# A change to a kernel

A Trainium2 kernel in raw Bass. Each change is traced through the code before it is run; then its result is given, and at the end why.

## The inputs

The reference program's inputs, by name, type and shape:

~~~text
x: float32 [64, 32, 256]
itok_B_1_198: int32 [64]
itok_B_0_6: int32 [64]
itok_Bx257_0_4111: int32 [64, 257]
itok_B_37_3939: int32 [64]
itok_B_0_3: int32 [64]
L0_cond_weights: float32 [200, 32, 32]
L0_ffn_W1: float32 [1024, 256]
L0_ffn_W2: float32 [256, 1024]
L0_ffn_W3: float32 [1024, 256]
L1_cond_W: float32 [256, 256]
L1_cond_A: float32 [8, 16, 256]
L1_cond_Bm: float32 [8, 256, 16]
L1_cond_scalings: float32 [8]
L1_ffn_gate: float32 [256, 32]
L1_ffn_gate_up_proj: float32 [32, 256, 192]
L1_ffn_down_proj: float32 [32, 96, 256]
L2_cond_Wq: float32 [256, 256]
L2_cond_Wk: float32 [128, 256]
L2_cond_Wv: float32 [128, 256]
L2_cond_Wo: float32 [256, 256]
L2_cond_q_norm_scale: float32 [32]
L2_cond_k_norm_scale: float32 [32]
L2_cond_k_blocks: float32 [4112, 4, 16, 32]
L2_cond_v_blocks: float32 [4112, 4, 16, 32]
L2_ffn_Wr: float32 [256, 1]
L2_ffn_br: float32 [1]
L2_ffn_W1: float32 [256, 1024]
L2_ffn_b1: float32 [1024]
L2_ffn_W2: float32 [1024, 256]
L2_ffn_b2: float32 [256]
L3_cond_W_base: float32 [256, 256]
L3_cond_Wt: float32 [256, 256]
L3_cond_A: float32 [4, 16, 256]
L3_cond_B_w: float32 [4, 256, 16]
L3_cond_Wp: float32 [256, 256]
L3_cond_scaling: float32 [4]
L3_ffn_gate_w: float32 [8, 256]
L3_ffn_w1: float32 [8, 352, 256]
L3_ffn_w2: float32 [8, 256, 176]
L3_ffn_shared_gate_up_w: float32 [1408, 256]
L3_ffn_shared_down_w: float32 [256, 704]
L3_ffn_shared_gate_w: float32 [1, 256]
~~~

## The kernel

This version passes the check below. Parts that the changes do not touch are left out, as marked.

~~~python
from contextlib import ExitStack
import numpy as np
import concourse.bass as bass
from concourse import mybir
ALU = mybir.AluOpType
ACT = mybir.ActivationFunctionType
F32 = mybir.dt.float32
BF16 = mybir.dt.bfloat16
FR = mybir.dt.float32r
I32 = mybir.dt.int32
X = mybir.AxisListType.X
P = 128
B, S, D = 64, 32, 256
T = B * S
KD = D // P
NT = T // P
CH = 512
NCH = T // CH
TPC = CH // P
BPT, BPC = P // S, CH // S
H0 = 1024
E1, K1, F1 = 32, 4, 96
E3, K3, F3, FS = 8, 2, 176, 704
R = 16
G, GS, HD = 4, 2, 32
BLOCK, WINDOW, NBLK, NROWS = 16, 128, 257, 4112
WB = WINDOW // BLOCK + S // BLOCK + 1
WK = WB * BLOCK
NEWB = S // BLOCK + 1
SEGS = NEWB * B
WG = 8
WGR = WG * WB
ROW = BLOCK * 2 * G * HD
KW = G * HD
SEL = 4
H2 = 1024
EPS = 1e-6
FAR = float(2 ** 17)
MASKED = -1e30
def pieces(total):
    return [min(P, total - a) for a in range(0, total, P)]
class Moe:
    def __init__(self, experts, chosen, shared, rank, total, step0, chunk0, acc0, piece0, split_down, high0):
        self.E, self.K, self.Z = experts, chosen, rank
        self.EW = experts + shared
        self.RW = self.EW + self.EW % 2
        self.shared = shared
        self.total = total
        self.widths = pieces(total)
        self.M = len(self.widths)
        self.step0, self.chunk0, self.acc0, self.piece0 = step0, chunk0, acc0, piece0
        self.split_down, self.high0 = split_down, high0
        self.links = 18 if shared else 16
M0 = H0 // P
SLOTS = 3
# ... lines 56 to 59 left out
TAIL_LINKS = 17
O_CREDIT = 16
MAGIC = 1.5 * 2 ** 23
TWO_PI_HI = 6.28125
TWO_PI_LO = float(2 * np.pi - 6.28125)
def constants():
# ... lines 66 to 72 left out
    seg_j, seg_b = np.repeat(np.arange(NEWB), B), np.tile(np.arange(B), NEWB)
    c = np.arange(WK)
    sel_t, sel_b = np.repeat(np.arange(TPC), BPT * SEL), np.tile(np.repeat(np.arange(BPT), SEL), TPC)
    def rows(x):
        return np.broadcast_to(np.asarray(x, np.float32).reshape(1, -1), (P, np.size(x)))
    late = {
# ... lines 79 to 87 left out
        "rank": rows(np.tile(np.arange(SEL), TPC * BPT)),
# ... lines 89 to 103 left out
    def sels(L, owner):
        x = np.zeros((P, L.M * P), np.float32)
        for j in range(3):
            x[j * L.EW + owner, np.arange(L.total)] = 1
        return x
# ... lines 109 to 115 left out
    def pack(d):
        at, out, o = {}, [], 0
        for name, x in d.items():
            x = np.asarray(x, np.float32).reshape(P, -1)
            at[name] = (o, x.shape[1])
            o += x.shape[1]
            out.append(x)
        return at, np.ascontiguousarray(np.concatenate(out, axis=1))
    return pack(late), pack(first), pack(cast)
class Chain:
    def __init__(self, eng, sem, base=0):
        self.eng, self.sem, self.base, self.n = eng, sem, base, 0
    def link(self, ins):
        self.n += 1
        ins.then_inc(self.sem, 1)
        self.eng.wait_ge(self.sem, self.base + self.n)
def build(nc, a):
    (late_at, _), (first_at, _), (cast_at, _) = constants()
    with ExitStack() as ctx:
        base = {}
        def sb(name, shape, dt=F32):
            base[name] = -(-nc.sbuf_base // 32) * 32
            return ctx.enter_context(nc.sbuf_tensor(name, shape, dt))
        def rounded(name, host, word, shape):
            assert word % 8 == 0
            return nc.alloc_sbuf_tensor_at(name, [P] + shape, FR, offset=base[host] + 4 * word).ap()
        def sem(name):
            return ctx.enter_context(nc.semaphore(name))
        ps = ctx.enter_context(nc.psum_tensor("ps", [P, 8, 512], F32))
        newblk = nc.dram_tensor("newblk", (SEGS, ROW), F32).ap()
        tab_d = nc.dram_tensor("tab_d", (B, WB), F32).ap()
        dest_d = nc.dram_tensor("dest_d", (B, NEWB * BLOCK), F32).ap()
        tok_d = nc.dram_tensor("tok_d", (B, S), I32).ap()
        xT = sb("xT", [P, KD, T])
        yT = sb("yT", [P, KD, T])
        qT = yT
        big = sb("big", [P, 2 * KD * N3 + L3.M * D])
        l1_gate = big[:, 0:KD * N1].rearrange("p (k n) -> p k n", k=KD)
# ... lines 154 to 156 left out
        l3_down = big[:, 2 * KD * N3:].rearrange("p (m n) -> p m n", n=D)
        stage = big[:, 0:2 * ROW].rearrange("p (j n) -> p j n", j=2)
        rest = big[:, 2 * ROW:]
        early = sb("early", [P, 12288])
        l0_w1 = early[:, 0:2048].rearrange("p (k n) -> p k n", k=KD)
        l0_w3 = early[:, 2048:4096].rearrange("p (k n) -> p k n", k=KD)
        l0_down = early[:, 4096:6144].rearrange("p (m n) -> p m n", n=D)
        w2mix = early[:, 6144:8192].rearrange("p (c n) -> p c n", n=D)
        xrows = early[:, 8192:12288].rearrange("p (i n) -> p i n", n=D)
        l1_down = early[:, 6144:12288].rearrange("p (m n) -> p m n", n=D)
        kvw = early[:, 0:ROW].rearrange("p (o n) -> p o n", o=BLOCK)
        halves = [early[:, ROW:2 * ROW], big[:, 2 * KD * N3:2 * KD * N3 + ROW]]
        kv2 = [x[:, j * (ROW // 2):(j + 1) * (ROW // 2)].rearrange("p (h b n) -> p h b n", h=2, b=BPT)
               for x in halves for j in range(2)]
        scr = early[:, 2 * ROW:3 * ROW]
        qkn = scr[:, 0:1536]
        sqr = scr[:, 1536:3072]
        kvrow = scr[:, 3072:4096].rearrange("p (t n) -> p t n", t=TPC)
        KTs = scr[:, 0:352].rearrange("p (s n) -> p s n", s=2)
        Pex = scr[:, 352:1056].rearrange("p (s h n) -> p s h n", s=2, h=2)
        Pn = scr[:, 1056:1760].rearrange("p (s h n) -> p s h n", s=2, h=2)
        PTs = scr[:, 1760:2784].rearrange("p (s h n) -> p s h n", s=2, h=2)
        Qbd = scr[:, 3072:4096].rearrange("p (s b n) -> p s b n", s=2, b=2)
        acol = scr[:, 2784:2800].rearrange("p (a s h) -> p a s h", a=4, s=2)
        mid = sb("mid", [P, 6144])
        F = {n: mid[:, 3072 + o:3072 + o + w] for n, (o, w) in first_at.items()}
        first_n = sum(w for _, w in first_at.values())
        assert 3072 + first_n <= 6144
        seen = mid[:, 0:3072]
        wqkv = mid[:, 0:1024].rearrange("p (k n) -> p k n", k=KD)
        wo = mid[:, 1024:1536].rearrange("p (g n) -> p g n", g=GS)
        w21 = mid[:, 1536:3584].rearrange("p (k n) -> p k n", k=KD)
        w22 = mid[:, 3584:5632].rearrange("p (m n) -> p m n", n=D)
# ... lines 190 to 201 left out
        C = {n: late[:, o:o + w] for n, (o, w) in late_at.items()}
        ident = C["ident"]
        identb = sb("identb", [P, P], BF16)
        tselb = sb("tselb", [P, BPT, P], BF16)
        selb = sb("selb", [P, L1.M * P], BF16)
        maskb = sb("maskb", [P, NT * WK], BF16)
        cosb = sb("cosb", [P, NT, HD // 2])
        sinb = sb("sinb", [P, NT, HD // 2])
        gain = sb("gain", [P, (G * GS + G) * HD])
        wr = sb("wr", [P, D])
        b21 = sb("b21", [P, H2 // P])
# ... lines 213 to 216 left out
        small3 = sb("small3", [P, KD, D + L3.RW])
        work = sb("work", [P, 2560])
        silu = work[:, 0:1536].rearrange("p (s n) -> p s n", s=SLOTS)
        hid = [work[:, 1536:2048], work[:, 2048:2560], mid[:, 4096:4608]]
        hidh = [rounded("hidh0", "work", 1536, [CH]), rounded("hidh1", "work", 2048, [CH]),
                rounded("hidh2", "mid", 4096, [CH])]
# ... lines 223 to 227 left out
        ycur = sb("ycur", [P, KD, CH])
# ... lines 229 to 253 left out
        kcol = sb("kcol", [P, 2, TPC * 12])
# ... lines 255 to 274 left out
        tok_i = sb("tok_i", [P, NT], I32)
        seg_i = sb("seg_i", [P, 2], I32)
        cur_i = sb("cur_i", [P, 3 * TPC], I32)
# ... lines 278 to 290 left out
        def split_matmul(out, weights, rows, start, stop):
            (wh, wl), (xh, xl) = weights, rows
            for n, (w, x) in enumerate(((wh, xh), (wh, xl), (wl, xh))):
                last = nc.tensor.matmul(out, w, x, start=start and n == 0,
                                        stop=stop and n == 2)
            return last
        def pe_gate_up(m, w, gate, up, ylow=ylow1):
            cols = slice(m * P, m * P + w)
            for bank, weights in ((m % 2, gate), (2 + m % 2, up)):
                for k in range(KD):
                    last = split_matmul(ps[0:w, bank, :], [x[:, cols] for x in weights[k]],
                                        (yhigh[:, k, :], ylow[:, k, :]), k == 0, k == KD - 1)
            last.then_inc(s["gu_ready"], 1)
        def pe_down(pe, m, w, down, split, step, last_m, high=hidh):
            pe.wait_ge(s["hid_ready"], step + m + 1)
            for d in range(KD):
                cols = slice(d * P, (d + 1) * P)
                if not split:
                    last = nc.tensor.matmul(ps[:, 6 + d, :], down[0:w, m, cols], hid[m % SLOTS][0:w, :],
                                            start=(m == 0), stop=(m == last_m))
                else:
                    last = split_matmul(ps[:, 6 + d, :], [x[0:w, m, cols] for x in down],
                                        (high[m % SLOTS][0:w, :], hidl[0:w, m % SLOTS, :]), m == 0, m == last_m)
            if m == last_m:
                last.then_inc(s["acc_ready"], 1)
        def act_high(act, m, w, step, high=hidh):
            act.wait_ge(s["hfull_ready"], step + m + 1)
            nc.scalar.activation(high[m % SLOTS][0:w, :], silu[0:w, m % SLOTS, :], ACT.Copy)\
                .then_inc(s["hhigh_ready"], 1)
        def dve_low(dve, m, w, step, high=hidh):
            dve.wait_ge(s["hhigh_ready"], step + m + 1)
            nc.vector.tensor_tensor(hidl[0:w, m % SLOTS, :], silu[0:w, m % SLOTS, :], high[m % SLOTS][0:w, :],
                                    ALU.subtract).then_inc(s["hid_ready"], 1)
        def act_silu(act, m, w, step):
            act.wait_ge(s["gu_ready"], step + m + 1)
            nc.scalar.activation(silu[0:w, m % SLOTS, :], ps[0:w, m % 2, :], ACT.Silu).then_inc(s["silu_ready"], 1)
        def dve_residual(dve, tc, acc0):
            dve.wait_ge(s["acc_ready"], tc + acc0 + 1)
            for d in range(KD):
                cols = xT[:, d, bass.ds(tc * CH, CH)]
                last = nc.vector.tensor_tensor(cols, ps[:, 6 + d, :], cols, ALU.add)
            last.then_inc(s["acc_used"], 1)
        def moe_pe(pe, L, tc, wbase, wa, wb, gate, up, down):
            step, n, piece = tc * L.M + L.step0, tc + L.chunk0, tc * L.M + L.piece0
# ... lines 335 to 355 left out
            def spread(m):
                w = L.widths[m]
                nc.tensor.matmul(ps[0:w, 4 + m % 2, :], selb[0:3 * L.EW, m * P:m * P + w], partsT[0:3 * L.EW, :],
                                 start=True, stop=True).then_inc(s["w_ready"], 1)
            high = hidh3 if L.shared else hidh
            for m in range(L.M):
# ... lines 362 to 364 left out
                if m == 1:
# ... lines 366 to 373 left out
                    spread(1)
                    pe.wait_ge(s["acc_used"], tc + L.acc0)
                if m >= 2:
                    if L.split_down:
# ... lines 378 to 384 left out
        def moe_act(act, L, tc):
            step, n = tc * L.M + L.step0, tc + L.chunk0
            act.wait_ge(s["y_ready"], n + 1)
            for d in range(KD):
                last = nc.scalar.activation(yhigh[:, d, :], ps[:, 2 + d, :], ACT.Copy)
            last.then_inc(s["ycur_ready"], 1)
            act.wait_ge(s["shifted"], n + 1)
            last = nc.scalar.activation(rt[1][:, 0:TPC * L.E], rt[0][:, 0:TPC * L.E], ACT.Exp)
            if L.shared:
                last = nc.scalar.activation(rcol[:, 3, :], rcol[:, 4, :], ACT.Exp, scale=-1.0)
            last.then_inc(s["exp_ready"], 1)
            act_silu(act, 0, L.widths[0], step)
            act_silu(act, 1, L.widths[1], step)
            act.wait_ge(s["partsT_ready"], n + 1)
            nc.scalar.activation(partsT[0:3 * L.EW, :], ps[:, 5, :].bitcast(BF16)[0:3 * L.EW, 0:CH],
                                 ACT.Copy).then_inc(s["partsT_used"], 1)
            for m in range(2, L.M):
                if L.split_down:
                    for h in range(0 if m == 2 else m - 1, m):
                        act_high(act, h, L.widths[h], tc * L.M + L.high0, hidh3)
                act_silu(act, m, L.widths[m], step)
            if L.split_down:
                act_high(act, L.M - 1, L.widths[-1], tc * L.M + L.high0, hidh3)
        def moe_dve(dve, L, li, tc, chain_sem):
# ... lines 409 to 421 left out
            E, EW = L.E, L.EW
            flat = TPC * E
            def tiles(x, e=E):
                return x[:, 0:TPC * e].rearrange("p (t e) -> p t e", t=TPC)
            def over(col, e=E):
                return col.broadcast_to([P, TPC, e])
# ... lines 428 to 430 left out
            nc.vector.sem_inc(s["passed"], 1)
# ... lines 432 to 478 left out
        rows16 = newblk.rearrange("s (o n) -> (s o) n", n=2 * KW)
        SC = 1.0 / 16.0
        block = ctx.enter_context(nc.Block())
        @block.sync
        def _(sp):
# ... lines 484 to 490 left out
            sp.dma_start(early[:, 0:4096], a["w13"]).then_inc(s["w0"], 16)
            sp.dma_start(xT[:, :, :], a["xT"]).then_inc(s["x"], 16)
            for dst, name in ((small1, "small1"), (b1s, "b1"), (small3, "small3"), (adapt_i, "adapt"),
                              (adapt_s, "adapt_s")):
# ... lines 495 to 511 left out
            with nc.allow_non_contiguous_dma(reason="2048 words"):
                sp.dma_start(tok_i[:, :], tok_d.rearrange("(i b) t -> (b t) i", b=BPT)).then_inc(s["tokld"], 16)
            sp.wait_ge(s["seggot"], 32)
            sp.dma_start(newblk[0:P, :], stage[:, 0, :]).then_inc(s["segst"], 16)
            sp.dma_start(newblk[P:SEGS, :], stage[0:B, 1, :]).then_inc(s["segst"], 16)
            sp.wait_ge(s["segst"], 32)
            sp.wait_ge(s["tokst"], 1)
            sp.dma_start(l1_gate, a["gate1"]).then_inc(s["big1"], 16)
            sp.dma_start(l1_up, a["up1"]).then_inc(s["big1"], 16)
            sp.wait_ge(s["acc_used"], NCH)
            sp.dma_start(l1_down, a["down1"]).then_inc(s["down1"], 16)
            sp.wait_ge(s["acc_used"], 2 * NCH)
            sp.dma_start(mid[:, 0:1024], a["l2w"][:, 0:1024]).then_inc(s["wqkv"], 16)
            k0 = first_at["key"][0]
            assert first_at["keyless"][0] == k0 + WK
            sp.dma_start(early[:, 7168:7168 + 2 * WK], a["first"][:, k0:k0 + 2 * WK]).then_inc(s["keys"], 16)
            sp.dma_start(mid[:, 1024:5632], a["l2w"][:, 1024:5632]).then_inc(s["l2w"], 16)
            sp.dma_start(big[:, 0:2 * KD * N3], a["gu3"]).then_inc(s["big3"], 16)
            with sp.Fori(0, NCH) as tc:
                for t in range(TPC):
                    slot = t % 2
                    sp.wait_ge(s["gnew0" if slot == 0 else "gnew1"], (tc * 2 + t // 2 + 1) * 16)
                    nc.sync.sem_inc(s["passed"], 1)
                    sp.wait_ge(s["o_ps"], tc * BPC + (O_CREDIT - BPC + BPT * (t + 1)))
                    for q in range(BPT):
                        for h, (i0, i1) in enumerate(((0, 6), (6, WB))):
                            sp.dma_start(kv2[t][0:(i1 - i0) * BLOCK, h, q, :],
                                         kvw[slot * 64 + q * WB + i0:slot * 64 + q * WB + i1, :, :])\
                                .then_inc(s["shuf0" if slot == 0 else "shuf1"], 16)
            sp.wait_ge(s["acc_used"], 3 * NCH)
            sp.dma_start(raw3, a["raw3"]).then_inc(s["raw3"], 16)
            sp.dma_start(l3_down, a["down3"]).then_inc(s["big3"], 16)
            with sp.Fori(0, NCH) as tc:
                sp.wait_ge(s["acc_used"], tc + 3 * NCH + 1)
                sp.dma_start(a["out"][:, :, bass.ds(tc * CH, CH)], xT[:, :, bass.ds(tc * CH, CH)])\
                    .then_inc(s["s_out"], 16)
            sp.wait_ge(s["s_out"], 16 * NCH)
        @block.gpsimd
        def _(pool):
            def gather(out, src, idx, signal, **kw):
                nc.gpsimd.indirect_dma_start(
                    out=out, out_offset=None, in_=src, in_offset=bass.IndirectOffsetOnAxis(ap=idx, axis=0), **kw
                ).then_inc(signal, 16)
            nc.gpsimd.memset(work[:, 0:2048], 0.0).then_inc(s["wzero"], 1)
            pool.wait_ge(s["condx"], 1)
            for i in range(NT):
                gather(wrows[:, i, :], a["cond_w"], cond_x[:, i:i + 1], s["wrows"])
            o1, o2 = cast_at["identb"][0], cast_at["sel1"][0]
            pool.dma_start(identb[:, :], a["cast"][:, o1:o1 + P]).then_inc(s["castb"], 16)
            pool.dma_start(tselb[:, :, :], a["cast"][:, o1 + P:o2].rearrange("p (q n) -> p q n", q=BPT))\
                .then_inc(s["castb"], 16)
            pool.dma_start(selb[:, :], a["cast"][:, o2:o2 + L1.M * P]).then_inc(s["castb"], 16)
            pool.wait_ge(s["condidx"], 1)
            gather(stage[:, 0, :], a["cache"], seg_i[:, 0:1], s["seggot"])
            gather(stage[0:B, 1, :], a["cache"], seg_i[0:B, 1:2], s["seggot"])
            pool.wait_ge(s["segst"], 32)
            pool.wait_ge(s["tokld"], 32)
            with pool.Fori(0, NCH) as tc:
                nc.gpsimd.tensor_copy(cur_i[:, 0:TPC], tok_i[:, bass.ds(tc * TPC, TPC)]).then_inc(s["curidx"], 1)
                pool.wait_ge(s["curidx"], tc + 1)
                pool.wait_ge(s["roped"], tc + 1)
                pool.wait_ge(s["v_ready"], tc + 1)
                nc.gpsimd.sem_inc(s["passed"], 1)
                for t in range(TPC):
                    nc.gpsimd.indirect_dma_start(
                        out=rows16, out_offset=bass.IndirectOffsetOnAxis(ap=cur_i[:, t:t + 1], axis=0),
                        in_=kvrow[:, t, :], in_offset=None, bounds_check=SEGS * BLOCK - 1, oob_is_err=False,
                    ).then_inc(s["scattered"], 16)
                pool.wait_ge(s["scattered"], (tc + 1) * (16 * TPC))
                nc.gpsimd.sem_inc(s["passed"], 1)
            pool.wait_ge(s["scattered"], 16 * NT)
            pool.wait_ge(s["masked"], 1)
            pool.wait_ge(s["qkv_end"], 1)
            nc.gpsimd.memset(Qbd, 0.0).then_inc(s["qzero"], 1)
            pool.wait_ge(s["qzero"], 1)
            o3 = cast_at["sel3"][0]
            pool.dma_start(selb[:, 0:L3.M * P], a["cast"][:, o3:o3 + L3.M * P]).then_inc(s["sel3"], 16)
            def old_blocks(t):
                slot = t % 2
                gather(early[slot * 64:slot * 64 + BPT * WB, 0:ROW], a["cache"], cur_i[0:BPT * WB, 4 + t:5 + t],
                       s["gold0" if slot == 0 else "gold1"])
            def new_blocks(tc, t):
                slot = t % 2
                pool.wait_ge(s["gold0" if slot == 0 else "gold1"], (tc * 2 + t // 2 + 1) * 16)
                nc.gpsimd.sem_inc(s["passed"], 1)
                gather(early[slot * 64:slot * 64 + BPT * WB, 0:ROW], newblk, cur_i[0:BPT * WB, 8 + t:9 + t],
                       s["gnew0" if slot == 0 else "gnew1"], bounds_check=SEGS - 1, oob_is_err=False)
            with pool.Fori(0, NCH) as tc:
                nc.gpsimd.tensor_copy(cur_i[0:BPT * WB, 4:8], win_i[:, bass.ds(tc * TPC, TPC)])
                nc.gpsimd.tensor_copy(cur_i[0:BPT * WB, 8:12], new_i[:, bass.ds(tc * TPC, TPC)])\
                    .then_inc(s["curidx2"], 1)
                pool.wait_ge(s["curidx2"], tc + 1)
                nc.gpsimd.sem_inc(s["passed"], 1)
                for t in range(TPC):
                    if t >= 2:
                        pool.wait_ge(s["shuf0" if t % 2 == 0 else "shuf1"], (tc * 2 + t // 2) * (16 * 2 * BPT))
                        nc.gpsimd.sem_inc(s["passed"], 1)
                    old_blocks(t)
                    if t >= 1:
                        new_blocks(tc, t - 1)
                new_blocks(tc, TPC - 1)
                pool.wait_ge(s["shuf0"], (tc * 2 + 2) * (16 * 2 * BPT))
                pool.wait_ge(s["shuf1"], (tc * 2 + 2) * (16 * 2 * BPT))
                nc.gpsimd.sem_inc(s["passed"], 1)
        @block.scalar
        def _(act):
# ... lines 618 to 620 left out
            for g in range(0, 8, 2):
                act.wait_ge(s["y0"], g + 1)
                nc.scalar.activation(yT[:, g % 2, (g // 2) * CH:(g // 2 + 1) * CH], ps[:, g, :], ACT.Copy)\
                    .then_inc(s["y0s"], 1)
            act.wait_ge(s["y0"], 8)
            act.wait_ge(s["w0"], 16)
            nc.scalar.activation(l0_high, early[:, 0:4096], ACT.Copy).then_inc(s["w0h"], 1)
            act.wait_ge(s["had"], 1)
            nc.scalar.activation(l0_down2[0], ps[:, 0:4, :].rearrange("p c (m n) -> p (c m) n", n=D), ACT.Copy).then_inc(s["down0"], 1)
            with act.Fori(0, NCH) as tc:
                act.wait_ge(s["gu_done"], tc + 1)
                nc.scalar.activation(yhigh, yT[:, :, bass.ds(tc * CH, CH)], ACT.Copy).then_inc(s["ycur_ready"], 1)
                for m in range(M0 + 1):
                    if m >= 1:
                        act_high(act, m - 1, P, tc * M0)
                    if m < M0:
                        act_silu(act, m, P, tc * M0)
            act.wait_ge(s["acc_used"], NCH)
            act.wait_ge(s["big1"], 32)
            act.wait_ge(s["tokst"], 1)
            for k in range(KD):
                nc.scalar.activation(l1_gateh[:, k, :], l1_gate[:, k, :], ACT.Copy).then_inc(s["w1h"], 1)
                nc.scalar.activation(l1_uph[k], l1_up[:, k, :], ACT.Copy).then_inc(s["w1h"], 1)
            with act.Fori(0, NCH) as tc:
                moe_act(act, L1, tc)
            with act.Fori(0, NCH) as tc:
                act.wait_ge(s["acc_used"], 2 * NCH)
                nc.scalar.activation(ycur[:, :, :], xT[:, :, bass.ds(tc * CH, CH)], ACT.Copy)\
                    .then_inc(s["xs_ready"], 1)
                act.wait_ge(s["qkv_ready"], tc + 1)
                nc.scalar.activation(sqr.rearrange("p (t n) -> p t n", t=TPC), ps[:, 0:4, 0:384], ACT.Square)\
                    .then_inc(s["squared"], 1)
                nc.scalar.activation(kvrow[:, :, KW:2 * KW], ps[:, 0:4, 384:512], ACT.Copy).then_inc(s["v_ready"], 1)
                act.wait_ge(s["ssq_ready"], tc + 1)
                nc.scalar.activation(kcol[:, 0, :], kcol[:, 1, :], ACT.Sqrt).then_inc(s["root_ready"], 1)
                act.wait_ge(s["qps_ready"], tc + 1)
                nc.scalar.activation(qT[:, :, bass.ds(tc * CH, CH)], ps[:, 4:6, :], ACT.Copy)\
                    .then_inc(s["qsb_ready"], 1)
                act.wait_ge(s["scattered"], (tc + 1) * (16 * TPC))
            act.wait_ge(s["qsb_ready"], NCH)
            nc.scalar.activation(rcol[:, 3, :], rcol[:, 1, :], ACT.Copy).then_inc(s["qkv_end"], 1)
            def keys_out(tc, n):
                act.wait_ge(s["kt_ps"], tc * BPC + (n + 1))
                nc.scalar.activation(KTs[:, n % 2, :], ps[:, n % 2, 0:WK], ACT.Copy).then_inc(s["kt_sb"], 1)
            def exponentials(tc, n):
                act.wait_ge(s["nb_ready"], tc * BPC + (n + 1))
                for h in range(2):
                    last = nc.scalar.activation(Pex[:, n % 2, h, :], ps[:, 2 + n % 2, h * WK:(h + 1) * WK], ACT.Exp,
                                                bias=acol[:, 1, n % 2, h:h + 1], scale=SC,
                                                accum_out=acol[:, 2, n % 2, h:h + 1])
                last.then_inc(s["p_ready"], 1)
            def probs_out(tc, n):
                act.wait_ge(s["pt_ps"], tc * BPC + (n + 1))
                nc.scalar.activation(PTs[0:96, n % 2, 0, :], ps[0:96, 4 + n % 2, 0:256], ACT.Copy)
                nc.scalar.activation(PTs[0:80, n % 2, 1, :], ps[0:80, 4 + n % 2, 256:512], ACT.Copy)\
                    .then_inc(s["pt_sb"], 1)
            with act.Fori(0, NCH) as tc:
                for n in range(BPC + 2):
                    if n < BPC:
# ... lines 680 to 684 left out
                act.wait_ge(s["ytok_ps"], tc + 1)
                nc.scalar.activation(ytok.rearrange("p (a b) n -> p a (b n)", a=2), ps[:, 0:2, :], ACT.Copy)\
                    .then_inc(s["ytok_sb"], 1)
                act.wait_ge(s["lex_ready"], tc + 1)
                nc.scalar.activation(lexe, lex, ACT.Exp).then_inc(s["lexe_ready"], 1)
                act.wait_ge(s["fx_ps"], tc + 1)
                nc.scalar.activation(fx, ps[:, 3, 0:128].rearrange("p (d n) -> p d n", d=KD), ACT.Copy)\
                    .then_inc(s["fx_sb"], 1)
                act.wait_ge(s["pwt_ps"], tc + 1)
                nc.scalar.activation(pwT[0:64, :], ps[0:64, 4, :], ACT.Copy).then_inc(s["pwt_sb"], 1)
                act.wait_ge(s["h_ps"], tc + 1)
                for m in range(H2 // P):
# ... lines 697 to 699 left out
                act.wait_ge(s["outl_ps"], tc + 1)
                nc.scalar.activation(outl[0:64, :], ps[0:64, 0, 0:256], ACT.Copy).then_inc(s["outl_sb"], 1)
            act.wait_ge(s["fin_ready"], 1)
            nc.scalar.activation(awt[:, :, :], ps[:, 0, 0:128].rearrange("p (k n) -> p k n", k=KD), ACT.Copy)
            nc.scalar.activation(wpb[:, :], ps[0:64, 1, 0:256], ACT.Copy).then_inc(s["fint_sb"], 1)
            act.wait_ge(s["acc_used"], 3 * NCH)
            act.wait_ge(s["big3"], 16)
            for k in range(KD):
                nc.scalar.activation(l3_gateh[:, k, :], l3_gate[:, k, :], ACT.Copy).then_inc(s["w3h"], 1)
                nc.scalar.activation(l3_uph[:, k, :], l3_up[:, k, :], ACT.Copy).then_inc(s["w3h"], 1)
            act.wait_ge(s["big3"], 32)
            nc.scalar.activation(l3_down2[0], l3_down, ACT.Copy).then_inc(s["w3h"], 1)
            with act.Fori(0, NCH) as tc:
                moe_act(act, L3, tc)
        @block.vector
        def _(dve):
# ... lines 716 to 788 left out
            def over_o(x):
                return x.unsqueeze(1).broadcast_to([P, BLOCK, B])
# ... lines 791 to 828 left out
            WR = BPT * WB
# ... lines 830 to 851 left out
            dve.wait_ge(s["x"], 16)
            with dve.Fori(0, NCH) as tc:
                dve.wait_ge(s["ycur_ready"], tc + 1)
                nc.vector.tensor_tensor(ylow1, yT[:, :, bass.ds(tc * CH, CH)], yhigh, ALU.subtract).then_inc(s["ylow_ready"], 1)
                for m in range(M0):
                    dve.wait_ge(s["silu_ready"], tc * M0 + (m + 1))
# ... lines 858 to 865 left out
            for k in range(KD):
# ... lines 867 to 870 left out
                nc.vector.tensor_tensor(l1_upl[:, k, :], l1_up[:, k, :], l1_uph[k],
                                        ALU.subtract).then_inc(s["w1l"], 1)
            with dve.Fori(0, NCH) as tc:
                moe_dve(dve, L1, 0, tc, s["stdlinks"])
                dve_residual(dve, tc, L1.acc0)
# ... lines 876 to 879 left out
            NH = G * GS + G
# ... lines 881 to 883 left out
            ch.link(nc.vector.tensor_scalar(hi, off0, float(WINDOW), None, ALU.add))
            ch.link(nc.vector.tensor_tensor(least, hi, kv, ALU.subtract))
            def per_tile(x):
                return x[:, 0:NT].unsqueeze(2).broadcast_to([P, NT, WK])
            def per_key(x):
                return x.unsqueeze(1).broadcast_to([P, NT, WK])
            ma = early[:, 0:NT * WK].rearrange("p (i c) -> p i c", i=NT)
            mb = early[:, ROW:ROW + NT * WK].rearrange("p (i c) -> p i c", i=NT)
            ch.link(nc.vector.tensor_tensor(ma, per_key(keyless), per_tile(off0), ALU.is_gt))
            ch.link(nc.vector.tensor_tensor(mb, per_key(keyless), per_tile(hi), ALU.is_le))
            ch.link(nc.vector.tensor_tensor(ma, ma, mb, ALU.mult))
            ch.link(nc.vector.tensor_tensor(mb, per_key(keynum), per_tile(least), ALU.is_ge))
            ch.link(nc.vector.tensor_tensor(ma, ma, mb, ALU.mult))
            nc.vector.tensor_scalar(maskb[:, :], early[:, 0:NT * WK], -MASKED, MASKED, ALU.mult, ALU.add)\
                .then_inc(s["masked"], 1)
            with dve.Fori(0, NCH) as tc:
                ch = Chain(dve, s["qklinks"], tc * 7)
                dve.wait_ge(s["squared"], tc + 1)
                ch.link(nc.vector.tensor_reduce(kcol[:, 0, :], sqr.rearrange("p (h d) -> p h d", d=HD), X, ALU.add))
                nc.vector.tensor_scalar(kcol[:, 1, :], kcol[:, 0, :], 1.0 / HD, EPS, ALU.mult, ALU.add)\
                    .then_inc(s["ssq_ready"], 1)
                dve.wait_ge(s["root_ready"], tc + 1)
                ch.link(nc.vector.reciprocal(kcol[:, 1, :], kcol[:, 0, :]))
                qk4 = qkn.rearrange("p (t h d) -> p t h d", t=TPC, d=HD)
                for t in range(TPC):
                    last = nc.vector.tensor_tensor(
                        qk4[:, t, :, :], ps[:, t, 0:384].rearrange("p (h d) -> p h d", d=HD),
                        kcol[:, 1, t * NH:(t + 1) * NH].unsqueeze(2).broadcast_to([P, NH, HD]), ALU.mult)
                ch.link(last)
                qk3 = qkn.rearrange("p (t n) -> p t n", t=TPC)
                ch.link(nc.vector.tensor_tensor(qk3, qk3, gain[:, :].unsqueeze(1).broadcast_to([P, TPC, NH * HD]),
                                                ALU.mult))
                def trig(table):
                    return table[:, bass.ds(tc * TPC, TPC), :].unsqueeze(2).broadcast_to([P, TPC, NH, HD // 2])
                def temp(x):
                    return x.rearrange("p (t h d) -> p t h d", t=TPC, d=HD // 2)
                low, high = qk4[:, :, :, 0:HD // 2], qk4[:, :, :, HD // 2:HD]
                tmp = [temp(sqr[:, 0:768]), temp(sqr[:, 768:1536]), temp(work[:, 0:768]), temp(work[:, 1024:1792])]
                nc.vector.tensor_tensor(tmp[0], low, trig(cosb), ALU.mult)
                nc.vector.tensor_tensor(tmp[1], high, trig(sinb), ALU.mult)
                nc.vector.tensor_tensor(tmp[2], high, trig(cosb), ALU.mult)
                ch.link(nc.vector.tensor_tensor(tmp[3], low, trig(sinb), ALU.mult))
                k4 = kvrow[:, :, 0:KW].rearrange("p t (g d) -> p t g d", g=G)
                nq = G * GS
                nc.vector.tensor_tensor(low[:, :, 0:nq, :], tmp[0][:, :, 0:nq, :], tmp[1][:, :, 0:nq, :], ALU.subtract)
                nc.vector.tensor_tensor(high[:, :, 0:nq, :], tmp[2][:, :, 0:nq, :], tmp[3][:, :, 0:nq, :], ALU.add)
                ch.link(nc.vector.tensor_tensor(k4[:, :, :, 0:HD // 2], tmp[0][:, :, nq:, :], tmp[1][:, :, nq:, :],
                                                ALU.subtract))
                ch.link(nc.vector.tensor_tensor(k4[:, :, :, HD // 2:], tmp[2][:, :, nq:, :], tmp[3][:, :, nq:, :],
                                                ALU.add))
                nc.vector.tensor_copy(kcol[:, 0, 0:1], kcol[:, 1, 0:1]).then_inc(s["roped"], 1)
                assert ch.n == 7
            def block_diagonals(tc, n):
                if n >= 4:
                    dve.wait_ge(s["s_ps"], tc * BPC + (n - 2))
                q = Qbd[:, (n // 2) % 2, :, :].rearrange("p b (g h t) -> p b g h t", g=G, h=GS)
                for g in range(G):
                    rows = slice(g * HD, (g + 1) * HD)
                    src = qT[rows, :, bass.ds(tc * CH + n * S, 2 * S)].rearrange("p h (b t) -> p b h t", b=2)
                    last = nc.vector.tensor_copy(q[rows, :, g, :, :], src)
                last.then_inc(s["qbd_ready"], 2)
            def normalise(tc, n):
                dve.wait_ge(s["rr_ready"], tc * BPC + (n + 1))
                for h in range(2):
                    last = nc.vector.tensor_scalar(Pn[:, n % 2, h, :], Pex[:, n % 2, h, :],
                                                   acol[:, 3, n % 2, h:h + 1], None, ALU.mult)
                last.then_inc(s["pn_ready"], 1)
            def maxima(tc, n):
                dve.wait_ge(s["s_ps"], tc * BPC + (n + 1))
                nc.vector.tensor_reduce(acol[:, 0, n % 2, :],
                                        ps[:, 2 + n % 2, 0:2 * WK].rearrange("p (h c) -> p h c", h=2), X, ALU.max)\
                    .then_inc(s["mlinks"], 1)
                dve.wait_ge(s["mlinks"], tc * BPC + (n + 1))
                nc.vector.tensor_scalar(acol[:, 1, n % 2, :], acol[:, 0, n % 2, :], -SC, None, ALU.mult)\
                    .then_inc(s["nb_ready"], 1)
            def sums(tc, n):
                dve.wait_ge(s["p_ready"], tc * BPC + (n + 1))
                nc.vector.reciprocal(acol[:, 3, n % 2, :], acol[:, 2, n % 2, :]).then_inc(s["rr_ready"], 1)
            def values_out(tc, n):
                dve.wait_ge(s["o_ps"], tc * BPC + (O_CREDIT + n + 1))
                nc.vector.tensor_copy(oT[:, :, n * S:(n + 1) * S],
                                      ps[:, 6 + n % 2, 0:GS * S].rearrange("p (h t) -> p h t", h=GS))\
                    .then_inc(s["o_sb"], 1)
            dve.wait_ge(s["qzero"], 1)
            with dve.Fori(0, NCH) as tc:
                block_diagonals(tc, 0)
                for n in range(1, BPC + 3):
# ... lines 971 to 976 left out
                    if n <= BPC:
                        sums(tc, n - 1)
                        normalise(tc, n - 1)
                ch = Chain(dve, s["chain2"], tc * TAIL_LINKS)
                dve.wait_ge(s["ytok_sb"], tc + 1)
                ch.link(nc.vector.tensor_tensor(ywr, ytok, wr[:, :].unsqueeze(1).broadcast_to([P, TPC, D]), ALU.mult))
                ch.link(nc.vector.tensor_reduce(lcol[:, 0, :], ywr, X, ALU.add))
                ch.link(nc.vector.tensor_scalar(lcol[:, 1, :], lcol[:, 0, :], br[:, 0:1], None, ALU.add))
                def r3(x):
                    return x[:, 0:P].rearrange("p (t e) -> p t e", t=TPC)
                def const(x):
                    return x.unsqueeze(1).broadcast_to([P, TPC, S])
                def over(x, n=S):
                    return x.unsqueeze(2).broadcast_to([P, TPC, n])
# ... lines 991 to 993 left out
                nc.vector.sem_inc(s["passed"], 1)
# ... lines 995 to 1005 left out
                ch.link(nc.vector.tensor_tensor(r3(rt[4]), r3(rt[3]), const(C["before"]), ALU.mult))
                ch.link(nc.vector.tensor_tensor(r3(rt[3]), r3(rt[4]), r3(rt[2]), ALU.add))
                ch.link(nc.vector.tensor_reduce(lcol[:, 3, :], r3(rt[3]), X, ALU.add))
                NP = TPC * BPT * SEL
# ... lines 1010 to 1037 left out
        def _(pe):
            nc.tensor.sem_inc(s["o_ps"], O_CREDIT)
            pe.wait_ge(s["rowps"], 1)
            nc.tensor.matmul(ps[:, 7, 0:256], C["ones"][0:B, :], diag4[0:B, :, :], start=True, stop=True)\
# ... lines 1042 to 1057 left out
            pe.wait_ge(s["w0l"], 2)
            nc.tensor.sem_inc(s["gu_done"], 1)
            with pe.Fori(0, NCH) as tc:
                pe.wait_ge(s["ylow_ready"], tc + 1)
                for m in range(M0):
# ... lines 1063 to 1065 left out
                    if m == M0 - 1:
                        nc.tensor.sem_inc(s["gu_done"], 1)
                    if m >= 2:
                        pe_down(pe, m - 2, P, l0_down2, True, tc * M0, M0 - 1)
                for m in (M0 - 2, M0 - 1):
                    pe_down(pe, m, P, l0_down2, True, tc * M0, M0 - 1)
                pe.wait_ge(s["acc_used"], tc + 1)
            pe.wait_ge(s["small1"], 80)
            pe.wait_ge(s["castb"], 48)
            pe.wait_ge(s["down1"], 16)
            pe.wait_ge(s["w1l"], 1 + 2 * KD)
            with pe.Fori(0, NCH) as tc:
                moe_pe(pe, L1, tc, small1[:, :, 0:D], small1[:, :, D:D + P], b1s,
                       [(l1_gateh[:, k, :], l1_gatel[:, k, :]) for k in range(KD)],
                       [(l1_uph[k], l1_upl[:, k, :]) for k in range(KD)], l1_down)
            pe.wait_ge(s["wqkv"], 16)
            with pe.Fori(0, NCH) as tc:
                pe.wait_ge(s["xs_ready"], tc + 1)
                for t in range(TPC):
                    for k in range(KD):
                        last = nc.tensor.matmul(ps[:, t, :], ycur[:, k, t * P:(t + 1) * P], wqkv[:, k, :],
                                                start=(k == 0), stop=(k == KD - 1))
                last.then_inc(s["qkv_ready"], 1)
                pe.wait_ge(s["roped"], tc + 1)
                pe.wait_ge(s["v_ready"], tc + 1)
                for t in range(TPC):
                    for h in range(GS):
                        last = nc.tensor.transpose(ps[:, 4 + h, t * P:(t + 1) * P],
                                                   qkn.rearrange("p (t n) -> p t n", t=TPC)[:, t, h * P:(h + 1) * P],
                                                   ident)
                last.then_inc(s["qps_ready"], 1)
            pe.wait_ge(s["qsb_ready"], NCH)
            pe.wait_ge(s["l2w"], 16)
            pe.wait_ge(s["masked"], 1)
            def keys(tc, n):
                t, q = n // BPT, n % BPT
                if q == 0:
                    pe.wait_ge(s["shuf0" if t % 2 == 0 else "shuf1"], (tc * 2 + t // 2 + 1) * (16 * 2 * BPT))
                nc.tensor.transpose(ps[:, n % 2, 0:96], kv2[t][0:96, 0, q, 0:KW], ident[0:96, 0:96])
                nc.tensor.transpose(ps[:, n % 2, 96:WK], kv2[t][0:80, 1, q, 0:KW], ident[0:80, 0:80])\
                    .then_inc(s["kt_ps"], 1)
            def scores(tc, n):
                pe.wait_ge(s["kt_sb"], tc * BPC + (n + 1))
                pe.wait_ge(s["qbd_ready"], tc * BPC + (n + 1))
                for h in range(2):
                    out = ps[:, 2 + n % 2, h * WK:(h + 1) * WK]
                    nc.tensor.matmul(out, Qbd[:, (n // 2) % 2, n % 2, h * P:(h + 1) * P], KTs[:, n % 2, :], start=True, stop=False)
                    last = nc.tensor.matmul(out, tselb[:, n % BPT, :],
                                            maskb[:, bass.ds(tc * (TPC * WK) + (n // BPT) * WK, WK)],
                                            start=False, stop=True)
                last.then_inc(s["s_ps"], 1)
            def probs(tc, n):
                pe.wait_ge(s["pn_ready"], tc * BPC + (n + 1))
                bank = ps[:, 4 + n % 2, :]
                for h in range(2):
                    nc.tensor.transpose(bank[0:96, h * P:(h + 1) * P], Pn[:, n % 2, h, 0:96], ident)
                for h in range(2):
                    last = nc.tensor.transpose(bank[0:80, 256 + h * P:256 + (h + 1) * P], Pn[:, n % 2, h, 96:WK],
                                               ident)
                last.then_inc(s["pt_ps"], 1)
            def values(tc, n):
                t, q = n // BPT, n % BPT
                pe.wait_ge(s["pt_sb"], tc * BPC + (n + 1))
                if n >= 2:
                    pe.wait_ge(s["o_sb"], tc * BPC + (n - 1))
                for g in range(G):
                    for h, r in ((0, 96), (1, 80)):
                        last = nc.tensor.matmul(ps[g * HD:(g + 1) * HD, 6 + n % 2, 0:GS * S],
                                                kv2[t][0:r, h, q, KW + g * HD:KW + (g + 1) * HD],
                                                PTs[0:r, n % 2, h, g * GS * S:(g + 1) * GS * S],
                                                start=(h == 0), stop=(h == 1))
                last.then_inc(s["o_ps"], 1)
            with pe.Fori(0, NCH) as tc:
# ... lines 1139 to 1162 left out
                NP = TPC * BPT * SEL
# ... lines 1164 to 1187 left out
                last.then_inc(s["acc_ready"], 1)
                pe.wait_ge(s["acc_used"], tc + 2 * NCH + 1)
            pe.wait_ge(s["raw3"], 16)
            aT, wt, bn, wpT = raw3[:, :, 0:64], raw3[:, :, 64:320], raw3[:, :, 320:384], raw3[:, :, 384:640]
# ... lines 1192 to 1206 left out
def kernel(**inputs):
# ... lines 1208 to 1212 left out
    def fold(w):
        return w.reshape(KD, P, -1).transpose(1, 0, 2)
    def tokens(x):
        return _np.repeat(x, S).reshape(NT, P).T
# ... lines 1217 to 1226 left out
    scal3 = _np.tile(_np.repeat(v["L3_cond_scaling"], R), 2)
# ... lines 1228 to 1230 left out
    arrays = {
        "cond": tokens(v["itok_B_1_198"]),
        "kv": _np.concatenate([tokens(kvlen), _np.tile(kvlen, 2)[:, None]], axis=1),
# ... lines 1234 to 1266 left out
    arrays["gain"] = _np.broadcast_to(_np.concatenate([_np.tile(arrays.pop("gq"), G * GS),
                                                       _np.tile(arrays.pop("gk"), G)])[None], (P, 384))
    nc = _bacc.Bacc("TRN2", target_bir_lowering=False, num_devices=1)
    sent, a = {}, {}
    for name, x in arrays.items():
        x = _np.ascontiguousarray(x)
        sent[f"in_{name}"] = x
        a[name] = nc.dram_tensor(f"in_{name}", x.shape, _mybir.dt.from_np(x.dtype), kind="ExternalInput").ap()
    a["out"] = nc.dram_tensor("out_x", (P, KD, T), _mybir.dt.float32, kind="ExternalOutput").ap()
# ... lines 1276 to 1280 left out
~~~

## The check

Each version is built for the chip and then run in the instruction-level simulator with its race detector on. The run must end, and the outputs must be finite and agree with the reference within bounds. A version can fail by a data race, a semaphore race, a deadlock, NaN or inf, wrong values, a read of memory that it has not written, or a refusal by the build. The simulator fills memory that was never written with NaN and refuses most reads of bytes that still belong to an earlier tile.

## Change 1, to the kernel above

~~~diff
--- before.py
+++ after.py
@@ -169,9 +169,10 @@
         kv2 = [x[:, j * (ROW // 2):(j + 1) * (ROW // 2)].rearrange("p (h b n) -> p h b n", h=2, b=BPT)
                for x in halves for j in range(2)]
         scr = early[:, 2 * ROW:3 * ROW]
-        qkn = scr[:, 0:1536]
-        sqr = scr[:, 1536:3072]
-        kvrow = scr[:, 3072:4096].rearrange("p (t n) -> p t n", t=TPC)
+        qkvs = [scr, halves[1]]
+        qkn = [x[:, 0:1536] for x in qkvs]
+        sqr = [x[:, 1536:3072] for x in qkvs]
+        kvrow = [x[:, 3072:4096].rearrange("p (t n) -> p t n", t=TPC) for x in qkvs]
         KTs = scr[:, 0:352].rearrange("p (s n) -> p s n", s=2)
         Pex = scr[:, 352:1056].rearrange("p (s h n) -> p s h n", s=2, h=2)
         Pn = scr[:, 1056:1760].rearrange("p (s h n) -> p s h n", s=2, h=2)
@@ -566,19 +567,16 @@
             gather(stage[0:B, 1, :], a["cache"], seg_i[0:B, 1:2], s["seggot"])
             pool.wait_ge(s["segst"], 32)
             pool.wait_ge(s["tokld"], 32)
-            with pool.Fori(0, NCH) as tc:
-                nc.gpsimd.tensor_copy(cur_i[:, 0:TPC], tok_i[:, bass.ds(tc * TPC, TPC)]).then_inc(s["curidx"], 1)
-                pool.wait_ge(s["curidx"], tc + 1)
-                pool.wait_ge(s["roped"], tc + 1)
-                pool.wait_ge(s["v_ready"], tc + 1)
-                nc.gpsimd.sem_inc(s["passed"], 1)
+            for c in range(NCH):
+                pool.wait_ge(s["roped"], c + 1)
+                pool.wait_ge(s["v_ready"], c + 1)
                 for t in range(TPC):
+                    i = c * TPC + t
                     nc.gpsimd.indirect_dma_start(
-                        out=rows16, out_offset=bass.IndirectOffsetOnAxis(ap=cur_i[:, t:t + 1], axis=0),
-                        in_=kvrow[:, t, :], in_offset=None, bounds_check=SEGS * BLOCK - 1, oob_is_err=False,
+                        out=rows16, out_offset=bass.IndirectOffsetOnAxis(ap=tok_i[:, i:i + 1], axis=0),
+                        in_=kvrow[c % 2][:, t, :], in_offset=None, bounds_check=SEGS * BLOCK - 1, oob_is_err=False,
                     ).then_inc(s["scattered"], 16)
-                pool.wait_ge(s["scattered"], (tc + 1) * (16 * TPC))
-                nc.gpsimd.sem_inc(s["passed"], 1)
+                pool.wait_ge(s["scattered"], (c + 1) * (16 * TPC))
             pool.wait_ge(s["scattered"], 16 * NT)
             pool.wait_ge(s["masked"], 1)
             pool.wait_ge(s["qkv_end"], 1)
@@ -643,20 +641,30 @@
                 nc.scalar.activation(l1_uph[k], l1_up[:, k, :], ACT.Copy).then_inc(s["w1h"], 1)
             with act.Fori(0, NCH) as tc:
                 moe_act(act, L1, tc)
-            with act.Fori(0, NCH) as tc:
-                act.wait_ge(s["acc_used"], 2 * NCH)
-                nc.scalar.activation(ycur[:, :, :], xT[:, :, bass.ds(tc * CH, CH)], ACT.Copy)\
-                    .then_inc(s["xs_ready"], 1)
-                act.wait_ge(s["qkv_ready"], tc + 1)
-                nc.scalar.activation(sqr.rearrange("p (t n) -> p t n", t=TPC), ps[:, 0:4, 0:384], ACT.Square)\
+            def rows_in(c):
+                nc.scalar.activation(ycur[:, :, :], xT[:, :, c * CH:(c + 1) * CH], ACT.Copy).then_inc(s["xs_ready"], 1)
+            def queries_out(c):
+                act.wait_ge(s["qps_ready"], c + 1)
+                nc.scalar.activation(qT[:, :, c * CH:(c + 1) * CH], ps[:, 4:6, :], ACT.Copy)\
+                    .then_inc(s["qsb_ready"], 1)
+            act.wait_ge(s["acc_used"], 2 * NCH)
+            act.wait_ge(s["masked"], 1)
+            rows_in(0)
+            for c in range(NCH):
+                act.wait_ge(s["qkv_ready"], c + 1)
+                nc.scalar.activation(sqr[c % 2].rearrange("p (t n) -> p t n", t=TPC), ps[:, 0:4, 0:384], ACT.Square)\
                     .then_inc(s["squared"], 1)
-                nc.scalar.activation(kvrow[:, :, KW:2 * KW], ps[:, 0:4, 384:512], ACT.Copy).then_inc(s["v_ready"], 1)
-                act.wait_ge(s["ssq_ready"], tc + 1)
+                if c >= 2:
+                    act.wait_ge(s["scattered"], (c - 1) * (16 * TPC))
+                nc.scalar.activation(kvrow[c % 2][:, :, KW:2 * KW], ps[:, 0:4, 384:512], ACT.Copy)\
+                    .then_inc(s["v_ready"], 1)
+                if c + 1 < NCH:
+                    rows_in(c + 1)
+                if c >= 1:
+                    queries_out(c - 1)
+                act.wait_ge(s["ssq_ready"], c + 1)
                 nc.scalar.activation(kcol[:, 0, :], kcol[:, 1, :], ACT.Sqrt).then_inc(s["root_ready"], 1)
-                act.wait_ge(s["qps_ready"], tc + 1)
-                nc.scalar.activation(qT[:, :, bass.ds(tc * CH, CH)], ps[:, 4:6, :], ACT.Copy)\
-                    .then_inc(s["qsb_ready"], 1)
-                act.wait_ge(s["scattered"], (tc + 1) * (16 * TPC))
+            queries_out(NCH - 1)
             act.wait_ge(s["qsb_ready"], NCH)
             nc.scalar.activation(rcol[:, 3, :], rcol[:, 1, :], ACT.Copy).then_inc(s["qkv_end"], 1)
             def keys_out(tc, n):
@@ -896,43 +904,44 @@
             ch.link(nc.vector.tensor_tensor(ma, ma, mb, ALU.mult))
             nc.vector.tensor_scalar(maskb[:, :], early[:, 0:NT * WK], -MASKED, MASKED, ALU.mult, ALU.add)\
                 .then_inc(s["masked"], 1)
-            with dve.Fori(0, NCH) as tc:
-                ch = Chain(dve, s["qklinks"], tc * 7)
-                dve.wait_ge(s["squared"], tc + 1)
-                ch.link(nc.vector.tensor_reduce(kcol[:, 0, :], sqr.rearrange("p (h d) -> p h d", d=HD), X, ALU.add))
+            for c in range(NCH):
+                ch = Chain(dve, s["qklinks"], c * 6)
+                dve.wait_ge(s["squared"], c + 1)
+                ch.link(nc.vector.tensor_reduce(kcol[:, 0, :], sqr[c % 2].rearrange("p (h d) -> p h d", d=HD), X, ALU.add))
                 nc.vector.tensor_scalar(kcol[:, 1, :], kcol[:, 0, :], 1.0 / HD, EPS, ALU.mult, ALU.add)\
                     .then_inc(s["ssq_ready"], 1)
-                dve.wait_ge(s["root_ready"], tc + 1)
+                dve.wait_ge(s["root_ready"], c + 1)
                 ch.link(nc.vector.reciprocal(kcol[:, 1, :], kcol[:, 0, :]))
-                qk4 = qkn.rearrange("p (t h d) -> p t h d", t=TPC, d=HD)
+                dve.wait_ge(s["v_ready"], c + 1)
+                qk4 = qkn[c % 2].rearrange("p (t h d) -> p t h d", t=TPC, d=HD)
                 for t in range(TPC):
                     last = nc.vector.tensor_tensor(
                         qk4[:, t, :, :], ps[:, t, 0:384].rearrange("p (h d) -> p h d", d=HD),
                         kcol[:, 1, t * NH:(t + 1) * NH].unsqueeze(2).broadcast_to([P, NH, HD]), ALU.mult)
                 ch.link(last)
-                qk3 = qkn.rearrange("p (t n) -> p t n", t=TPC)
+                qk3 = qkn[c % 2].rearrange("p (t n) -> p t n", t=TPC)
                 ch.link(nc.vector.tensor_tensor(qk3, qk3, gain[:, :].unsqueeze(1).broadcast_to([P, TPC, NH * HD]),
                                                 ALU.mult))
                 def trig(table):
-                    return table[:, bass.ds(tc * TPC, TPC), :].unsqueeze(2).broadcast_to([P, TPC, NH, HD // 2])
+                    return table[:, c * TPC:(c + 1) * TPC, :].unsqueeze(2).broadcast_to([P, TPC, NH, HD // 2])
                 def temp(x):
                     return x.rearrange("p (t h d) -> p t h d", t=TPC, d=HD // 2)
                 low, high = qk4[:, :, :, 0:HD // 2], qk4[:, :, :, HD // 2:HD]
-                tmp = [temp(sqr[:, 0:768]), temp(sqr[:, 768:1536]), temp(work[:, 0:768]), temp(work[:, 1024:1792])]
+                tmp = [temp(work[:, j * 768:(j + 1) * 768]) for j in range(3)] + [temp(sqr[c % 2][:, 0:768])]
                 nc.vector.tensor_tensor(tmp[0], low, trig(cosb), ALU.mult)
                 nc.vector.tensor_tensor(tmp[1], high, trig(sinb), ALU.mult)
                 nc.vector.tensor_tensor(tmp[2], high, trig(cosb), ALU.mult)
                 ch.link(nc.vector.tensor_tensor(tmp[3], low, trig(sinb), ALU.mult))
-                k4 = kvrow[:, :, 0:KW].rearrange("p t (g d) -> p t g d", g=G)
+                k4 = kvrow[c % 2][:, :, 0:KW].rearrange("p t (g d) -> p t g d", g=G)
                 nq = G * GS
                 nc.vector.tensor_tensor(low[:, :, 0:nq, :], tmp[0][:, :, 0:nq, :], tmp[1][:, :, 0:nq, :], ALU.subtract)
                 nc.vector.tensor_tensor(high[:, :, 0:nq, :], tmp[2][:, :, 0:nq, :], tmp[3][:, :, 0:nq, :], ALU.add)
                 ch.link(nc.vector.tensor_tensor(k4[:, :, :, 0:HD // 2], tmp[0][:, :, nq:, :], tmp[1][:, :, nq:, :],
                                                 ALU.subtract))
-                ch.link(nc.vector.tensor_tensor(k4[:, :, :, HD // 2:], tmp[2][:, :, nq:, :], tmp[3][:, :, nq:, :],
-                                                ALU.add))
-                nc.vector.tensor_copy(kcol[:, 0, 0:1], kcol[:, 1, 0:1]).then_inc(s["roped"], 1)
-                assert ch.n == 7
+                nc.vector.tensor_tensor(k4[:, :, :, HD // 2:], tmp[2][:, :, nq:, :], tmp[3][:, :, nq:, :], ALU.add)\
+                    .then_inc(s["roped"], 1)
+                dve.wait_ge(s["roped"], c + 1)
+                assert ch.n == 6
             def block_diagonals(tc, n):
                 if n >= 4:
                     dve.wait_ge(s["s_ps"], tc * BPC + (n - 2))
@@ -1079,21 +1088,28 @@
                        [(l1_gateh[:, k, :], l1_gatel[:, k, :]) for k in range(KD)],
                        [(l1_uph[k], l1_upl[:, k, :]) for k in range(KD)], l1_down)
             pe.wait_ge(s["wqkv"], 16)
-            with pe.Fori(0, NCH) as tc:
-                pe.wait_ge(s["xs_ready"], tc + 1)
+            def projections(c):
+                pe.wait_ge(s["xs_ready"], c + 1)
+                if c >= 1:
+                    pe.wait_ge(s["qklinks"], (c - 1) * 6 + 3)
                 for t in range(TPC):
                     for k in range(KD):
                         last = nc.tensor.matmul(ps[:, t, :], ycur[:, k, t * P:(t + 1) * P], wqkv[:, k, :],
                                                 start=(k == 0), stop=(k == KD - 1))
                 last.then_inc(s["qkv_ready"], 1)
-                pe.wait_ge(s["roped"], tc + 1)
-                pe.wait_ge(s["v_ready"], tc + 1)
+            def queries(c):
+                pe.wait_ge(s["roped"], c + 1)
                 for t in range(TPC):
                     for h in range(GS):
-                        last = nc.tensor.transpose(ps[:, 4 + h, t * P:(t + 1) * P],
-                                                   qkn.rearrange("p (t n) -> p t n", t=TPC)[:, t, h * P:(h + 1) * P],
-                                                   ident)
+                        last = nc.tensor.transpose(
+                            ps[:, 4 + h, t * P:(t + 1) * P],
+                            qkn[c % 2].rearrange("p (t n) -> p t n", t=TPC)[:, t, h * P:(h + 1) * P], ident)
                 last.then_inc(s["qps_ready"], 1)
+            projections(0)
+            for c in range(NCH):
+                if c + 1 < NCH:
+                    projections(c + 1)
+                queries(c)
             pe.wait_ge(s["qsb_ready"], NCH)
             pe.wait_ge(s["l2w"], 16)
             pe.wait_ge(s["masked"], 1)
~~~

### Trace

1. The diff, in its order.
- Buffers: `qkn`, `sqr` and `kvrow` become two-entry lists, in `scr` and in `halves[1]`.
- Pool: the loop is unrolled, takes indices from `tok_i`, and drops the `cur_i` copy, the `curidx` wait and `passed`.
- ACT: the loop is unrolled, with `rows_in(c+1)` early, `queries_out(c-1)` late, `scattered` awaited from c=2, and a new `masked` wait.
- DVE: chain of 6, new `v_ready` wait, `tmp` moved mostly into `work`, `roped` moved onto the last k4 write.
- PE: `projections(c+1)` precedes `queries(c)`, with a wait on `qklinks`.

2. Bytes of the second set. ROW = 16·2·4·32 = 4096 and N1 = 32·96 = 3072. With N3 = 8·176+704 = 2112, `halves[1]` is `big[:, 8448:12544]`. Does a live tensor lie there? `l1_up` ends at 12288 and overlaps, but ACT's first write to `sqr[1]` follows `acc_used` 2·NCH. The `gu3` DMA, free to run at this time, fills `big[:, 0:8448]` and stops just short. `down3` waits for 3·NCH. Some aliases of `rest` are left out; the `masked` wait also holds ACT until DVE's mask work ends.

3. Handover to attention. `kv2[2]` and `kv2[3]` share `halves[1]`. SP writes them only after `gnew`, which Pool issues after `scattered` 256 and `qkv_end`. `qkv_end` follows `qsb_ready` 4, so every transpose of `qkn` has been read out. `Qbd` is zeroed behind the same waits. Widths are 1536+1536+1024 = 4096, so nothing runs over.

4. Chain count. The links are reduce, reciprocal, last normalising product, gain, `tmp[3]`, and first k4 write: 6, matching the base `c * 6` and the assert. PE's value `(c - 1) * 6 + 3` is the last read of `ps[:, t, 0:384]`: 3 before projections(1), 9 before (2), 15 before (3). DVE waits after each link, so no later increment can stand in for an earlier one.

5. PSUM banks 0 to 3. ACT reads them for Square, then for V with `v_ready`. DVE waits `v_ready` c+1 before its own reads, so the two engines are apart there. The Trainium skill (PSUM page) says any two engines on one bank and quadrant collide, reads included; this added wait is what separates them. PE overwrites only after link 3, which follows both readers. For c=0 the first matmul waits on `xs_ready` 1, after `acc_used` 8.

6. Banks 4 and 5. Can `queries(c)` overwrite them while ACT copies queries c-1? In `queries(c)` itself PE waits only for `roped` c+1. That needs `root_ready` c+1, whose Sqrt stands after `queries_out(c-1)` on ACT. The skill's PSUM page calls the ScalarE queue strict FIFO. At c=1, `queries_out(0)` precedes Sqrt 1, which precedes the second `roped`. At c=3, `queries_out(2)` precedes Sqrt 3. The overlap is excluded.

7. Reuse of `qkn[c % 2]`. At c=2 DVE overwrites set 0, read by queries(0). Before that, `root_ready` 3 follows ACT's `queries_out(1)`, hence `qps_ready` 2, and PE had queries(0) earlier. c=3 works alike with set 1.

8. Reuse of `sqr[c % 2]`. Square at c=2 waits `qkv_ready` 3. Projections(2) waits `qklinks` 9, in DVE's trip 1, which starts after `dve.wait_ge(s["roped"], c + 1)` of trip 0. All reads of `tmp[3]` in trip 0 are complete. Within one trip, `tmp[3]` overwrites `sqr` after the linked reduce.

9. Reuse of `kvrow`. ACT writes V at c=2 after `scattered` 64 and at c=3 after 128. Pool waits for 64·(c+1) before the next four scatters, so 64 can only mean that all four of chunk 0 landed. DVE's K writes come after `v_ready` c+1, so they inherit this. Pool reads after both `roped` and `v_ready`.

10. `tok_i` as index. It is filled by DMA, and Pool's `tokld` 32 wait stands before the loop. A `[P,1]` column is the same form as `cond_x[:, i:i+1]`. `cur_i[:, 0:4]` has no printed reader left; attention uses 4 to 12. The removed `passed` increments are not awaited in any printed line.

11. `work` and `kcol`. `tmp[0..2]` occupy words 0 to 2304 of 2560; each view is 4·12·16 = 768. This newly covers 768:1024 and 1792:2304, hidden rows of L1. DVE's last residual waited on `acc_ready`, after PE finished those rows. The next trip writes `tmp` after its `roped` self-wait. For `kcol`, the reduce of c+1 follows the reciprocal link; the tensor_scalar writes column set 1 after link 3 of the previous trip. ACT's Sqrt is between `ssq_ready` and `root_ready`.

12. `ycur`. `rows_in(1)` follows `qkv_ready` 1, so projections(0) is done with it. The same holds for 2 and 3. PE then waits `xs_ready` c+1.

13. Is there a cycle? PE order is p0, p1, q0, p2, q1, p3, q2, q3. p1 needs xs 2 (ACT trip 0) and link 3 (needs Sqrt 0 and V 0, both before ACT waits on p1). q0 needs `roped` 1, available then. ACT trip 1 waits p1, issues V 1 and `rows_in(2)`, then waits q0, then Sqrt 1. p2 needs link 9 after Sqrt 1. ACT trip 2 waits p2 and `scattered` 64, which among the signals of these loops depends only on `roped` 1 and V 0. The last trip is like it, then `queries_out(3)` waits q3. `masked` depends on the keys DMA and DVE, not on ACT's new loop in any printed line. No cycle appears.

14. DVE's removed tail copy carried `roped`. The increment now sits on the last K write, behind the low, high and first K writes. The skill states VectorE's queue is strict FIFO, and the first K write's link wait already covers low and high. PE and Pool thus see complete rows.

15. Weighing. No fault is found. The riskiest new access is PE's write of banks 4 and 5 in `queries(c)`, closed indirectly by `queries_out(c - 1)` standing before the Sqrt that gives `root_ready`. The left-out aliases of `big` and `work` are the remaining risk. The forecast is a pass.

Verdict before the run: it passes the check (chance of passing: 82 in 100).

### Result

The version passed the check.

## Why change 1 passed

A near version failed with a data race:

~~~text
RaceCondition: Single-core race (core 0)
WRITE(kcol) without proper synchronization with prior op WRITE(kcol) which is DVE instruction #496, but this WRITE is only synchronized with DVE instructions through #495.
Prior Instruction I-1661 : DVE TensorCopy wait:S[qklinks]>=7 out=[dt.float32@kcol_set:[[96, 128], [1, 1]]] in=[dt.float32@kcol_set+48:[[96, 128], [1, 1]]]  update:S[roped]++1
Current Instruction I-1663 : DVE TensorReduce wait:S[squared]>=2 out=[dt.float32@kcol_set:[[96, 128], [1, 48]]] in=[dt.float32@big_set+9984:[[12800, 128], [32, 48], [1, 32]]] op=AluOpType.add axis=AxisListType.X  update:S[qklinks]++1
~~~

From that version to this one:

~~~diff
--- before.py
+++ after.py
@@ -906,5 +906,5 @@
                 .then_inc(s["masked"], 1)
             for c in range(NCH):
-                ch = Chain(dve, s["qklinks"], c * 7)
+                ch = Chain(dve, s["qklinks"], c * 6)
                 dve.wait_ge(s["squared"], c + 1)
                 ch.link(nc.vector.tensor_reduce(kcol[:, 0, :], sqr[c % 2].rearrange("p (h d) -> p h d", d=HD), X, ALU.add))
@@ -939,8 +939,8 @@
                 ch.link(nc.vector.tensor_tensor(k4[:, :, :, 0:HD // 2], tmp[0][:, :, nq:, :], tmp[1][:, :, nq:, :],
                                                 ALU.subtract))
-                ch.link(nc.vector.tensor_tensor(k4[:, :, :, HD // 2:], tmp[2][:, :, nq:, :], tmp[3][:, :, nq:, :],
-                                                ALU.add))
-                nc.vector.tensor_copy(kcol[:, 0, 0:1], kcol[:, 1, 0:1]).then_inc(s["roped"], 1)
-                assert ch.n == 7
+                nc.vector.tensor_tensor(k4[:, :, :, HD // 2:], tmp[2][:, :, nq:, :], tmp[3][:, :, nq:, :], ALU.add)\
+                    .then_inc(s["roped"], 1)
+                dve.wait_ge(s["roped"], c + 1)
+                assert ch.n == 6
             def block_diagonals(tc, n):
                 if n >= 4:
@@ -1092,5 +1092,5 @@
                 pe.wait_ge(s["xs_ready"], c + 1)
                 if c >= 1:
-                    pe.wait_ge(s["qklinks"], (c - 1) * 7 + 3)
+                    pe.wait_ge(s["qklinks"], (c - 1) * 6 + 3)
                 for t in range(TPC):
                     for k in range(KD):
~~~

The weak point was the trip boundary on DVE. Of DVE's work, PE's projections for the next chunk wait only for link 3, so `squared` for that chunk can arrive while DVE is still in the current trip. In the kernel before the change, ACT waited for `qps_ready` and `scattered` before the next trip. Both come after `roped`, so the next `squared` also followed it.

The near version lost that order but kept `nc.vector.tensor_copy(kcol[:, 0, 0:1], kcol[:, 1, 0:1])` as the last instruction, with no wait on `roped` in DVE's loop. Its message names that TensorCopy (I-1661) and the next TensorReduce (I-1663, `wait:S[squared]>=2`), both writing `kcol` word 0. The reduce was ordered only through DVE instruction #495, and the copy is #496.

This version drops the copy, so that write is gone. It puts `roped` on the last K write and adds `dve.wait_ge(s["roped"], c + 1)`. That wait also finishes the reads of `tmp[2]` and `tmp[3]` before the next trip.

The deciding rule comes from the message: DVE program order alone does not order two overlapping DVE writes; a wait or an explicit drain must cover the earlier one. Any harm from the near version on a chip is not run.

The trace in hindsight. The forecast was right. Steps 8 and 11 named the `roped` self-wait at the trip boundary.

Step 11 is false where it calls both newly covered ranges "hidden rows of L1". Words 768:1024 lie in `silu` (`work[:, 0:1536]`); only 1792:2304 lies in `hid`. The `acc_ready` order it gives still covers both.

Step 5 is false where it says that the added `v_ready` wait is what separates ACT's and DVE's reads of banks 0 to 3. The Sqrt that raises `root_ready` stands after the V copy on ACT's strict FIFO queue, so DVE's older wait on `root_ready` already keeps them apart.

Step 14 saw the tail copy removed but missed that its `kcol` write was the hazard. Recounting agrees on 8448:12544 (`big_set+9984` is 8448+1536), link values 3, 9 and 15, scatter values 64 and 128, and the PE order.

Steps 2 and 15 left doubts over unprinted aliases of `big` and `work`; the pass settles them for the simulator only.

To carry over. When a software-pipelined loop lets the next trip start from a mid-trip link, check that the last DVE instruction of each trip is covered by a wait or an explicit drain before the next trip writes or reuses its buffers, even on the same engine.
